# A change to a kernel

A Trainium2 kernel in raw Bass. Each change is traced through the code before it is run; then its result is given, and at the end why.

## The inputs

From the reference program:

~~~python
kernel_name = 'mk_cond_resid_d4_seqx_r4_f9c2e6'
~~~

The reference program's inputs, by name, type and shape:

~~~text
x: float32 [2, 1024, 256]
cond_64: float32 [2, 64]
fside_16xSxS_0: float32 [16, 1024, 1024]
mask_BxS_bf1: bool [2, 1024]
mask_BxS_bk0: bool [2, 1024]
L0_cond_wt: float32 [8, 256]
L0_cond_wg: float32 [8, 64]
L0_cond_w_gate: float32 [8, 256, 128]
L0_cond_w_up: float32 [8, 256, 128]
L0_cond_w_down: float32 [8, 128, 256]
L0_cond_sw_gate: float32 [256, 256]
L0_cond_sw_up: float32 [256, 256]
L0_cond_sw_down: float32 [256, 256]
L1_cond_g_norm: float32 [256]
L1_cond_Wq: float32 [256, 1024]
L1_cond_Wkv: float32 [256, 128]
L1_cond_q_scale: float32 [64]
L1_cond_k_scale: float32 [64]
L1_cond_null_attn_bias: float32 [16]
L1_cond_w0: float32 [1, 256]
L1_cond_b0: float32 [256]
L1_cond_g0: float32 [256]
L1_cond_w1: float32 [256, 256]
L1_cond_b1: float32 [256]
L1_cond_g1: float32 [256]
L1_cond_w2: float32 [256, 16]
L1_cond_b2: float32 [16]
L1_cond_Wout: float32 [1024, 256]
L1_cond_g_out: float32 [256]
L2_cond_g_in: float32 [256]
L2_cond_null_attn_bias: float32 [16]
L2_cond_Wq: float32 [256, 1024]
L2_cond_Wkv: float32 [256, 128]
L2_cond_Wo: float32 [1024, 256]
L2_cond_g_out: float32 [256]
L3_cond_g_norm: float32 [256]
L3_cond_Wq: float32 [256, 1024]
L3_cond_Wkv: float32 [256, 128]
L3_cond_q_scale: float32 [64]
L3_cond_k_scale: float32 [64]
L3_cond_null_attn_bias: float32 [16]
L3_cond_w0: float32 [1, 256]
L3_cond_b0: float32 [256]
L3_cond_g0: float32 [256]
L3_cond_w1: float32 [256, 256]
L3_cond_b1: float32 [256]
L3_cond_g1: float32 [256]
L3_cond_w2: float32 [256, 16]
L3_cond_b2: float32 [16]
L3_cond_Wout: float32 [1024, 256]
L3_cond_g_out: float32 [256]
~~~

## The kernel

This version passes the check below. Parts that the changes do not touch are left out, as marked.

~~~python
from contextlib import ExitStack, contextmanager
from itertools import count
import numpy as np
import concourse.bass as bass
from concourse import mybir
F32 = mybir.dt.float32
FR = mybir.dt.float32r
U8 = mybir.dt.uint8
U32 = mybir.dt.uint32
ALU = mybir.AluOpType
ACT = mybir.ActivationFunctionType
AX = mybir.AxisListType
P = 128
B, S, D = 2, 1024, 256
NT = S // P
NTT = B * NT
KD = D // P
H, DH = 16, 64
NPAIR = H // 2
# ... lines 20 to 22 left out
BANK = 512
BIG = 1e30
EPS = 1e-5
# ... lines 26 to 28 left out
    places, at = [], 0
    for width in widths:
        at = 0 if at + width > 4 * S else at
        places.append(at)
        at += width
    last = []
    for u, width in enumerate(widths):
        before = [n for n in range(u - len(widths), u)
                  if places[n] < places[u] + width and places[u] < places[n] + widths[n]]
# ... lines 38 to 40 left out
BIAS_AT, BIAS_AFTER = bias_places()
# ... lines 42 to 56 left out
    def __init__(self, eng, sem, start=0):
        self.eng, self.sem, self.start, self.n = eng, sem, start, 0
    def step(self, instruction):
        instruction.then_inc(self.sem, 1)
        self.n += 1
    def settle(self):
        self.eng.wait_ge(self.sem, self.start + self.n)
# ... lines 64 to 68 left out
class Place:
    def __init__(self, sems, marks, half, turn, per_half, size, pairs):
        self.sems, self.marks, self.half, self.turn, self.per_half = sems, marks, half, turn, per_half
        self.size, self.pairs = size, pairs
    def wait(self, eng, name, n):
        mark = self.marks[name]
        eng.wait_ge(self.sems[name], self.turn * mark + (self.half * self.per_half * mark + mark + n))
    def wait_loads(self, eng, name, per_turn, n):
        eng.wait_ge(self.sems[name], self.turn * per_turn + (self.half * self.per_half * per_turn + n))
# ... lines 78 to 97 left out
    for half in range(B):
# ... lines 99 to 114 left out
def tensors(nc):
    serial = next(SERIAL)
    with ExitStack() as stack:
        def sb(name, shape, dt=F32):
            return stack.enter_context(nc.sbuf_tensor(f"{name}_{serial}", shape, dt))
        def ps(name, shape, dt=F32):
            return stack.enter_context(nc.psum_tensor(f"{name}_{serial}", shape, dt))
# ... lines 122 to 124 left out
def f32(ap):
    return ap.bitcast(F32)
def three_products(eng, out, left, right, start, stop):
    pairs = ((0, 0), (0, 1), (1, 0))
    for n, (a, b) in enumerate(pairs):
        last = eng.matmul(out, left[a], right[b], start=start and n == 0, stop=stop and n == len(pairs) - 1)
    return last
def moe_route(nc, t, x, wt_t, cond_t, wg_t):
    CH = B * S // BANK
    TPC = NTT // CH
    NTR = 4
    names = ["w_in", "x_tr", "x_hi", "x_lo", "w_hl", "cond_mm", "lt", "lt_copy", "logits", "dve", "exp_in", "exp_out"]
    names += [f"x_in{c}" for c in range(CH)] + ["select_in"]
    with tensors(nc) as (sb, ps):
        ebc = sb("route_ebc", [P, NPAIR + 1, P])
        wt = sb("route_wt", [P, KD, E])
        wt_h, wt_l = (sb(f"route_wt_{n}", [P, KD, P], FR) for n in "hl")
# ... lines 142 to 155 left out
        tr = [ps(f"route_tr{n}", [P, BANK])[:, 0:KD * P] for n in range(NTR)]
# ... lines 157 to 159 left out
        with Phase(nc, t, names) as (block, s):
            @block.sync
            def _(eng):
                eng.dma_start(t["ident"][:], t["in_ident"]).then_inc(s["w_in"], 16)
# ... lines 164 to 209 left out
            def _(eng):
                for n in range(NTT):
                    eng.wait_ge(s["x_tr"], n + 1)
                    eng.activation(t["xt_h"][:, :, n * P:(n + 1) * P],
                                   tr[n % NTR].rearrange("p (k i) -> p k i", k=KD), ACT.Copy).then_inc(s["x_hi"], 1)
# ... lines 215 to 217 left out
                eng.activation(score[:], shifted[:], ACT.Exp).then_inc(s["exp_out"], 1)
            @block.vector
            def _(eng):
# ... lines 221 to 227 left out
                eng.tensor_tensor(wt_l[:, :, 0:E], wt[:], f32(wt_h[:, :, 0:E]), ALU.subtract).then_inc(s["w_hl"], 1)
# ... lines 229 to 231 left out
                def mean_logits(c):
                    eng.wait_ge(s["lt"], c + 1)
                    b = c * BANK // S
                    eng.tensor_scalar(lts[:, c * BANK:(c + 1) * BANK], lt[c % 2][0:E, :], cond_l[:, b:b + 1], 0.5,
                                      ALU.add, ALU.mult).then_inc(s["lt_copy"], 1)
                for n in range(NTT):
                    eng.wait_ge(s["x_hi"], n + 1)
                    eng.tensor_tensor(t["xt_l"][:, :, n * P:(n + 1) * P],
                                      tr[n % NTR].rearrange("p (k i) -> p k i", k=KD),
                                      f32(t["xt_h"][:, :, n * P:(n + 1) * P]), ALU.subtract).then_inc(s["x_lo"], 1)
# ... lines 242 to 252 left out
                eng.tensor_tensor(shifted[:], logits[:], top[:, :, 0:1].to_broadcast([P, NTT, E]),
                                  ALU.subtract).then_inc(s["exp_in"], 1)
# ... lines 255 to 263 left out
                def normalize(eps):
                    own.step(eng.tensor_reduce(total[:], score[:], AX.X, ALU.add))
                    own.settle()
                    if eps:
                        own.step(eng.tensor_scalar(total[:], total[:], eps, None, ALU.add))
                        own.settle()
                    own.step(eng.reciprocal(inv[:], total[:]))
                    own.settle()
# ... lines 272 to 282 left out
def moe_experts(nc, t, w_gate, w_up, w_down):
# ... lines 284 to 291 left out
    with tensors(nc) as (sb, ps):
        raw = sb("moe_raw", [P, PAR, WC])
        wh, wl = (sb(f"moe_w{n}", [P, PAR, WC], FR) for n in "hl")
# ... lines 295 to 297 left out
        hid_h, hid_l = (sb(f"moe_hid_{n}", [P, 2, BANK], FR) for n in "hl")
# ... lines 299 to 307 left out
        with Phase(nc, t, names) as (block, s):
            def load(eng, unit, q):
                one = bass.ds(unit, 1)
                for src, at in ((w_gate, 0), (w_up, KD * M)):
                    eng.dma_start(raw[:, q, at:at + KD * M].rearrange("p (k m) -> p k m", k=KD),
                                  src[one, :, :].rearrange("o (k p) m -> p (o k) m", p=P)).then_inc(s[f"w_in{q}"], 16)
                eng.dma_start(raw[:, q, 2 * KD * M:WC],
                              w_down[one, :, :].rearrange("o p d -> p (o d)")).then_inc(s[f"w_in{q}"], 16)
            @block.sync
            def _(eng):
                with eng.Fori(0, NU // PAR) as it:
                    turn = Turns(s, it, marks)
                    for q in range(PAR):
                        turn.wait(eng, "w_split", q + 1 - PAR)
# ... lines 322 to 325 left out
            def _(eng):
                def gate_up(turn, c):
                    q, tok = c // NC % PAR, c % NC
                    if c % NC == 0:
                        turn.wait(eng, "w_split", c // NC + 1)
# ... lines 331 to 347 left out
                def step(it, c, has):
                    turn = Turns(s, it, marks)
                    if has(c + 1, TURN):
                        gate_up(turn, c + 1)
                    if has(c - 1, TURN):
                        down_of(turn, c - 1)
# ... lines 354 to 356 left out
            def _(eng):
                def step(it, c, has):
                    if not has(c, TURN):
                        return
                    turn = Turns(s, it, marks)
                    turn.wait(eng, "gu", c + 1)
                    turn.wait(eng, "hidden", c - 1)
                    eng.activation(slope[:, c % 2, :], gate[c % 2][:], ACT.Copy, scale=0.01).then_inc(s["slope"], 1)
                    turn.wait(eng, "hidden", c + 1)
                    turn.wait(eng, "down", c - 1)
                    eng.activation(hid_h[:, c % 2, :], hid[:, c % 2, :], ACT.Copy).then_inc(s["hid_hi"], 1)
# ... lines 368 to 370 left out
            def _(eng):
                start(eng, s, marks, "hid_lo")
                with eng.Fori(0, NU // PAR) as it:
                    turn = Turns(s, it, marks)
                    for c in range(TURN):
                        turn.wait(eng, "hid_hi", c + 1)
                        eng.tensor_tensor(hid_l[:, c % 2, :], hid[:, c % 2, :], f32(hid_h[:, c % 2, :]),
                                          ALU.subtract).then_inc(s["hid_lo"], 1)
            @block.vector
            def _(eng):
                def split(turn, it, unit):
# ... lines 382 to 391 left out
                    eng.tensor_tensor(wl[:, q, :], raw[:, q, :], f32(wh[:, q, :]), ALU.subtract
                                      ).then_inc(s["w_split"], 1)
# ... lines 394 to 401 left out
                def add_down(turn, c):
# ... lines 403 to 405 left out
                    for i in range(TPC):
                        n = (c % NC) * TPC + i
                        last = eng.scalar_tensor_tensor(t["x"][:, n, :], down[c % 2][:, i, :], unit_w[:, q, n:n + 1],
                                                        t["x"][:, n, :], ALU.mult, ALU.add)
                    last.then_inc(s["added"], 1)
                def step(it, c, has):
                    turn = Turns(s, it, marks)
                    if has(c, TURN):
                        hidden(turn, c)
                    if has(c - 2, TURN):
                        add_down(turn, c - 2)
                    if c % NC == 2 and has(c // NC + 1, PAR):
                        split(turn, it, c // NC + 1)
                start(eng, s, marks, "w_split", "leaky", "w_hi", "hidden", "added")
                run(eng, step, *RUN)
                eng.wait_ge(s["added"], TURN * (NU // PAR + 1))
# ... lines 422 to 430 stand in the diff
        wx = sb("lw_wx", [P, KD, 2 * P])
        gain = sb("lw_gain", [P, KD])
        k0 = sb("lw_k0", [P, DH])
        k0n = sb("lw_k0n", [P, DH])
# ... lines 435 to 439 left out
        mask8 = sb("lw_mask8", [B, S], U8)
        pen = sb("lw_pen", [B, S])
        pen_r = sb("lw_pen_r", [B, S], FR)
        v0m = t["v0m"]
# ... lines 444 to 464 stand in the diff
                def load(name, dst, src):
                    eng.dma_start(dst, src).then_inc(s[name], 16)
                if normed:
# ... lines 468 to 473 stand in the diff
                    load("rb_in", b2[:], w["b2"].rearrange("(n o) -> n o", o=1))
                load("gain", gain[:], w["g_norm"])
                load("gain", mask8[:], mask)
                for at in (0, DH, VAL):
                    load("gain", wx[:, :, at:at + DH], w["Wkv"][:, at // VAL * DH:(at // VAL + 1) * DH].rearrange(
                        "(k p) n -> p k n", p=P))
                load("gain", k0[:], rows(cond[0, :]))
                for c in range(2):
                    load("gain", v0[c * DH:(c + 1) * DH, :], cond[1, :].rearrange("(d o) -> d o", o=1))
                if normed:
                    load("gain", kscale[:], rows(w["k_scale"]))
                    load("gain", qs[:], rows(w["q_scale"]))
                    for c in range(2):
                        load("gain", t["kscale"][c * DH:(c + 1) * DH, :], w["k_scale"].rearrange("(d o) -> d o", o=1))
                        load("gain", qcol[c * DH:(c + 1) * DH, :], w["q_scale"].rearrange("(d o) -> d o", o=1))
                load("gain", t["null_bias"][:], rows(w["null_attn_bias"]))
                load("gain", t["gain_out"][:], rows(w["g_out"]))
                load("in", wq[:], w["Wq"].rearrange("(k p) n -> p k n", p=P))
                eng.wait_ge(s["pen"], 1)
# ... lines 493 to 499 stand in the diff
                    eng.dma_start(t["bands"], bass.AP(t["brow"].tensor, P - 1, [[BROW, H], [-1, P], [1, S]])
                                  ).then_inc(t["bands_sem"], 16)
                eng.wait_ge(s["gain"], n_small)
                eng.wait_ge(s["in"], n_in)
                eng.wait_ge(s["pen_out"], 16 * B)
            def null_products(eng):
                eng.wait_ge(s["folded"], 1)
                eng.wait_ge(s["k0n"], 1)
                for k in range(KD):
                    last = eng.tensor_tensor(prod[:, k, :].rearrange("p (h d) -> p h d", h=H),
                                             wq[:, k, :].rearrange("p (h d) -> p h d", h=H),
                                             k0n[:].unsqueeze(1).to_broadcast([P, H, DH]), ALU.mult)
                last.then_inc(s["prod"], 1)
            def low_part(eng):
                eng.wait_ge(s["hi"], 1)
                eng.tensor_tensor(t["wq_l"][:], wq[:], f32(t["wq_h"][:]), ALU.subtract).then_inc(s["lo"], 1)
            @block.gpsimd
            def _(eng):
# ... lines 518 to 520 left out
                eng.wait_ge(s["lo"], 1)
            @block.vector
            def _(eng):
                own = Own(eng, s["dve"])
                rb = Own(eng, s["rb_dve"])
                def null_key():
# ... lines 527 to 529 left out
                    eng.tensor_scalar(pen_r[:], pen[:], BIG, -BIG, ALU.mult, ALU.add).then_inc(s["pen"], 1)
# ... lines 531 to 536 left out
                    if not normed:
                        eng.tensor_scalar(k0n[:], k0[:], DH ** -0.5, None, ALU.mult).then_inc(s["k0n"], 1)
# ... lines 539 to 543 left out
                    eng.tensor_reduce(ss[:], k0n[:], AX.X, ALU.add).then_inc(s["norm_in"], 1)
# ... lines 545 to 547 left out
                    own.step(eng.reciprocal(ss[:], ss[:]))
                    own.settle()
                    eng.scalar_tensor_tensor(k0n[:], k0[:], ss[:, 0:1], kscale[:], ALU.mult, ALU.mult
                                             ).then_inc(s["k0n"], 1)
                def null_columns():
                    eng.wait_ge(s["prod"], 1)
                    for k in range(KD):
                        own.step(eng.tensor_reduce(wx[:, k, NUL:NUL + H], prod[:, k, :].rearrange("p (h d) -> p h d", h=H),
                                                   AX.X, ALU.add))
                    own.settle()
                    own.step(eng.tensor_copy(t["wx_h"][:], wx[:]))
# ... lines 559 to 609 stand in the diff
                own.step(eng.memset(v0m[:], 0.0))
                own.step(eng.memset(wx[:, :, NUL + H:], 0.0))
                if not normed:
                    null_key()
                    null_products(eng)
                    low_part(eng)
                    null_columns()
# ... lines 617 to 632 stand in the diff
            def _(eng):
                def fold():
                    if normed:
                        eng.wait_ge(s["norm_in"], 1)
                        eng.activation(ss[:], ss[:], ACT.Sqrt).then_inc(s["norm"], 1)
                    eng.wait_ge(s["gain"], n_small)
                    eng.wait_ge(s["in"], n_in)
                    for k in range(KD):
                        last = eng.activation(wq[:, k, :], wq[:, k, :], ACT.Copy, scale=gain[:, k:k + 1])
                    last.then_inc(s["folded"], 1)
                    eng.wait_ge(s["folded"], 1)
                    eng.activation(t["wq_h"][:], wq[:], ACT.Copy).then_inc(s["hi"], 1)
                if not normed:
# ... lines 646 to 698 stand in the diff
    NCH = NTT // CT
    ORDER = (0, 2, 4, 6, 1, 3, 5, 7)
    ITEMS = 2 + NPAIR
    KEY, VALUE = 0, 1
    N = NCH * ITEMS
# ... lines 704 to 706 left out
    FIRST = HEAD_SLOTS if bias is None else BIAS_IN_FLIGHT
    names = ["dve", "var", "std", "xn", "xtr", "xt_hi", "xt_lo", "main", "sq", "ss", "norm", "inv", "inv_t",
             "r", "used", "k_hi", "k_lo", "q_hi", "q_lo_p", "q_lo_d", "vt", "v_tr", "v_out", "nul", "null"]
    names += [f"store{n}" for n in range(NST)] + ["first"]
    with tensors(nc) as (sb, ps):
        stats = sb("pj_stats", [P, NTT, 6])
        mv = sb("pj_mv", [P, NTT, 2])
        rstd = sb("pj_rstd", [P, NTT])
        xb = sb("pj_xb", [P, CT, D])
        xth, xtl = (sb(f"pj_xt{n}", [P, 2, KD, BANK], FR) for n in "hl")
        qh, ql = (sb(f"pj_q{n}", [P, NST, BANK], FR) for n in "hl")
# ... lines 718 to 738 left out
        def chunk(g, off, first=0):
# ... lines 740 to 756 left out
        with Phase(nc, t, names) as (block, s):
# ... lines 758 to 768 left out
            def _(eng):
                for q in range(NCH * NPAIR):
                    b, cols = place(q // NPAIR)
                    eng.wait_ge(s["q_hi"], q + 1)
                    eng.dma_start(t["q_dram"][b * NPAIR + pair(q), 0, :, cols], f32(qh[:, q % NST, :])).then_inc(s[f"store{q % NST}"], 16)
                    low_done(eng, s, q)
                    eng.dma_start(t["q_dram"][b * NPAIR + pair(q), 1, :, cols], f32(ql[:, q % NST, :])).then_inc(s[f"store{q % NST}"], 16)
# ... lines 776 to 788 left out
            def _(eng):
# ... lines 790 to 817 left out
                def sums(c, second):
                    eng.wait_ge(s["sq"], c * (ITEMS - 1) + (ITEMS - 1 if second else ITEMS // 2))
# ... lines 820 to 832 left out
                def spread(g):
                    c, i, q = item(g)
                    if i == VALUE:
                        return
                    r = r_number(c, i)
                    eng.wait_ge(s["inv"], c + 1)
                    if r >= 2:
                        eng.wait_ge(s["used"], r - 1)
                    which = NPAIR if i == KEY else pair(q)
                    eng.matmul(rps[r % 2][:], t["ebc"][:, which, :], inv_hl[:, c % 2, :], start=True, stop=True
                               ).then_inc(s["r"], 1)
# ... lines 844 to 862 left out
            def _(eng):
                def copy(out, in_, **scale):
                    return eng.activation(out, in_, ACT.Copy, **scale)
                def deviation(c):
                    eng.wait_ge(s["var"], c + 1)
                    at = slice(c * CT, (c + 1) * CT)
                    eng.activation(rstd[:, at], rstd[:, at], ACT.Sqrt).then_inc(s["std"], 1)
# ... lines 870 to 896 left out
                def key_high(c):
                    b, cols = place(c)
# ... lines 899 to 902 left out
                    else:
                        eng.wait_ge(s["main"], c * ITEMS + KEY + 1)
                        copy(out, mps[(c * ITEMS + KEY) % NMP][:], scale=DH ** -0.5).then_inc(s["k_hi"], 1)
# ... lines 906 to 918 left out
                def norms(c):
                    eng.wait_ge(s["ss"], 2 * c + 2)
                    eng.wait_ge(s["inv"], c)
                    eng.activation(nrm[:], ssp[:], ACT.Sqrt).then_inc(s["norm"], 1)
# ... lines 923 to 948 left out
            def _(eng):
                own = Own(eng, s["dve"])
                def statistics(c):
# ... lines 952 to 958 left out
                    eng.tensor_scalar(rstd[:, c * CT:(c + 1) * CT], mv[:, c * CT:(c + 1) * CT, 1], EPS, None, ALU.add
                                      ).then_inc(s["var"], 1)
                def standardize(c):
                    at = slice(c * CT, (c + 1) * CT)
                    eng.wait_ge(s["std"], c + 1)
# ... lines 964 to 1019 left out
                def key_low(c):
                    b, cols = place(c)
                    eng.wait_ge(s["k_hi"], c + 1)
                    out, high = t["k_lp"][0:DH, b, cols], f32(t["k_hh"][0:DH, b, cols])
                    if normed:
                        eng.tensor_tensor(out, kn[0:DH, :], high, ALU.subtract).then_inc(s["k_lo"], 1)
                    else:
                        eng.scalar_tensor_tensor(out, mps[(c * ITEMS + KEY) % NMP][0:DH, :], DH ** -0.5, high,
                                                 ALU.mult, ALU.subtract).then_inc(s["k_lo"], 1)
                def query_norms(c, i, q):
# ... lines 1030 to 1033 left out
                    eng.tensor_tensor(qn[:, q % NQN, :], qs[:, q % NQS, :], rps[r % 2][:], ALU.mult).then_inc(s["used"], 1)
                def query_low(c, i, q):
# ... lines 1036 to 1038 left out
                    eng.tensor_tensor(ql[:, q % NST, :], from_, f32(qh[:, q % NST, :]), ALU.subtract).then_inc(s["q_lo_d"], 1)
# ... lines 1040 to 1081 left out
def load_queries(eng, t, sem, g, pair):
    cols = slice((g % 2) * BANK, (g % 2 + 1) * BANK)
# ... lines 1084 to 1089 left out
        eng.dma_start(t["bias"][:, n * S:(n + 1) * S], t["bands"][one, :, :].rearrange("o p c -> p (o c)")).then_inc(sem, 16)
# ... lines 1091 to 1095 left out
def load_outputs(eng, t, sem, c):
    cols = slice((c % 2) * BANK, (c % 2 + 1) * BANK)
    pairs = slice(c // 2 * NPAIR, (c // 2 + 1) * NPAIR)
    eng.dma_start(t["o_in"][:, c % 2, :, :], t["o_dram"][pairs, :, cols].rearrange("a p i -> p a i")).then_inc(sem, 16)
def attend(nc, t, w, bias):
    HP = 2
    U = HP * NT * 2
# ... lines 1103 to 1106 left out
    NTR = 3
# ... lines 1108 to 1126 left out
    def weights_at(g, j):
        full = 4 * (g % 2)
# ... lines 1129 to 1132 left out
    with tensors(nc) as (sb, ps):
# ... lines 1134 to 1161 left out
        with Phase(nc, t, names) as (block, s):
# ... lines 1163 to 1165 left out
            def _(eng):
                def store(place, g):
                    place.wait(eng, "out", g + 1)
                    one = bass.ds(place.turn * HP + (place.half * NPAIR + g // 2), 1)
                    cols = slice((g % 2) * BANK, (g % 2 + 1) * BANK)
# ... lines 1171 to 1227 left out
            def _(eng):
# ... lines 1229 to 1243 left out
                def transposes(turn, u):
                    turn.wait(eng, ("norm_d", "norm_p")[u % 2], u // 2 + 1)
                    for m in range(first(u), first(u + 1)):
                        old = m - NTR
                        turn.wait(eng, ("ev_a", "ev_d")[old % 2], old // 2 + 1)
                        at, blocks = pieces[m % NPC]
                        for c in range(blocks):
                            here = ZERO + (at + c) * P
                            last = eng.transpose(t_ps[m % NTR][:, c * P:(c + 1) * P], row[:, u % RING, here:here + P],
                                                 t["ident"][:])
                        last.then_inc(s["tr"], 1)
# ... lines 1255 to 1270 left out
                def step(turn, n, has):
                    u = n - 2
                    if has(u, U):
                        transposes(turn, u)
                    if has(n + 3, U):
                        logits(turn, n + 3)
                    g = u // GU - 1
                    if u % GU in VALUES_AT and has(g, NGRP):
                        values(turn, g, VALUES_AT.index(u % GU))
# ... lines 1280 to 1282 left out
            def _(eng):
                start(eng, s, marks, "biased", "inv", "norm_d", "ev_d")
                def inverse(turn, u):
                    turn.wait(eng, "exp", u + 2)
                    two = slice(u % RING, u % RING + 2)
                    eng.reciprocal(inv[:, two], rsum[:, two]).then_inc(s["inv"], 1)
# ... lines 1289 to 1292 left out
                def add_bias(turn, u):
                    p, tile, side, width = unit(u)
                    turn.wait(eng, "null_in", u // 2 + 1)
                    turn.wait(eng, "tr", first(u - RING + 1))
                    turn.wait(eng, "qk", u + 1)
                    slot = (2 * p + side if toeplitz else u) % NBIAS
                    lo = (2 * p + side + 1) * S - width if toeplitz else BIAS_AT[u % U]
                    if not toeplitz:
                        turn.wait(eng, "diag", u + 1)
                    elif tile == 0:
                        turn.wait_loads(eng, f"bias{slot}", 16, 16 * (u // U + 1))
# ... lines 1304 to 1308 left out
                def step(turn, n, has):
                    if n % 2 == 1 and has(n, U):
                        inverse(turn, n - 1)
                    if has(n - 3, U):
                        evacuate(eng, turn, n - 3, eng.tensor_copy, 1, "ev_d")
                    if n % 2 == 1 and has(n, U):
                        normalize_even(turn, n - 1)
                    if has(n + 2, U):
                        add_bias(turn, n + 2)
# ... lines 1318 to 1339 left out
                def step(turn, n, has):
                    if has(n - 3, U):
                        evacuate(eng, turn, n - 3, copy, 0, "ev_a")
                    if has(n + 1, U):
                        exponent(turn, n + 1)
                    g = (n - 7) // GU - 1
                    if (n - 7) % GU == 0 and has(g, NGRP):
                        output(turn, g)
                    if turn.known() and 0 <= turn.turn < TURNS and turn.half < B - 1 and n % 6 == 0 and 12 <= n < 36:
                        out_weights(n // 6 - 2)
# ... lines 1350 to 1353 left out
            def _(eng):
                def mask_corner(turn, u):
                    p, tile, side, width = unit(u)
                    slot = u % NBIAS
                    turn.wait_loads(eng, f"bias{slot}", 16 * U // NBIAS, 16 * (u // NBIAS + 1))
                    eng.sem_inc(s["gate"], 1)
                    lo = BIAS_AT[u % U] + tile * P
# ... lines 1361 to 1385 left out
                def step(turn, n, has):
                    if not toeplitz and has(n + 4, U):
                        mask_corner(turn, n + 4)
                    if turn.known() and 0 <= turn.turn < TURNS and turn.half < B - 1 and n % 6 == 2 and 14 <= n < 38:
                        low_weights(n // 6 - 2)
                    if n % 2 == 0:
                        return
                    if has(n - 1, U):
                        normalize_odd(turn, n)
                        null_weights(turn, n - 1)
                    if has(n + 5, U):
                        null_logits(turn, n + 5)
# ... lines 1398 to 1401 left out
def close_layer(nc, t, out):
# ... lines 1403 to 1407 left out
    with tensors(nc) as (sb, ps):
        oh, ol = (sb(f"cl_o{n}", [P, SLOTS, NPAIR, P], FR) for n in "hl")
# ... lines 1410 to 1412 left out
        stats = sb("cl_stats", [P, NTT, 6])
        mv = sb("cl_mv", [P, NTT, 2])
        rstd = sb("cl_rstd", [P, NTT])
# ... lines 1416 to 1418 left out
        with Phase(nc, t, names) as (block, s):
# ... lines 1420 to 1444 left out
            def _(eng):
                def std(c):
                    at = slice(c * CT, (c + 1) * CT)
                    eng.wait_ge(s["var"], c + 1)
                    eng.activation(rstd[:, at], rstd[:, at], ACT.Sqrt).then_inc(s["std"], 1)
                def high(n):
# ... lines 1451 to 1455 left out
                    eng.activation(oh[:, n % SLOTS, :, :], o(n), ACT.Copy).then_inc(s["o_hi"], 1)
                def y_copy(n):
# ... lines 1458 to 1460 left out
                    eng.activation(y_of(n), yps[n % 2][:, 0:D], ACT.Copy).then_inc(s["y_copy"], 1)
# ... lines 1462 to 1464 left out
                eng.activation(null_out[:], vps[:, 0:D], ACT.Copy).then_inc(s["null_in"], 1)
                for n in range(NTT):
# ... lines 1467 to 1469 left out
                    eng.activation(nwt[:, n % 2, :], nps[n % 2][:, 0:P], ACT.Copy).then_inc(s["n_copy"], 1)
# ... lines 1471 to 1477 left out
            def _(eng):
# ... lines 1479 to 1482 left out
                for n in range(NTT):
                    if n >= 2:
                        eng.wait_ge(s["n_copy"], n - 1)
                    eng.transpose(nps[n % 2][:, 0:P], t["null_w"][:, n, :], t["ident"][:]).then_inc(s["n_tr"], 1)
# ... lines 1487 to 1498 left out
            def _(eng):
                own = Own(eng, s["dve"])
                def low(n):
# ... lines 1502 to 1509 left out
                def variances(c):
                    at = slice(c * CT, (c + 1) * CT)
                    own.settle()
                    eng.tensor_scalar(rstd[:, at], mv[:, at, 1], EPS, None, ALU.add).then_inc(s["var"], 1)
                def close(c):
                    at = slice(c * CT, (c + 1) * CT)
                    eng.wait_ge(s["std"], c + 1)
# ... lines 1517 to 1520 left out
                    last.then_inc(s["normal"], 1)
                    if c == NCH - 1:
                        eng.wait_ge(s["normal"], c + 1)
                        eng.wait_ge(s["added"], c)
                        half = y[:, c % 2, :, :]
                        own.step(eng.tensor_tensor(half, half, t["gain_out"][:].unsqueeze(1).to_broadcast([P, CT, D]), ALU.mult))
                        own.settle()
                        eng.tensor_tensor(t["x"][:, at, :], t["x"][:, at, :], half, ALU.add).then_inc(s["added"], 1)
# ... lines 1529 to 1544 left out
            def _(eng):
                for c in range(NCH - 1):
                    at = slice(c * CT, (c + 1) * CT)
                    half = y[:, c % 2, :, :]
                    eng.wait_ge(s["normal"], c + 1)
# ... lines 1550 to 1552 left out
                    eng.tensor_tensor(t["x"][:, at, :], t["x"][:, at, :], half, ALU.add).then_inc(s["added"], 1)
def program(nc, a, out):
# ... lines 1555 to 1557 left out
    with ExitStack() as stack, tensors(nc) as (sb, _):
# ... lines 1559 to 1565 left out
        t["ident"] = sb("ident", [P, P])
# ... lines 1567 to 1570 left out
        t["dist"] = sb("dist", [P, NT])
# ... lines 1572 to 1577 left out
        for layer, normed in ((1, True), (2, False), (3, True)):
# ... lines 1579 to 1583 left out
            bias = None if normed else a["fside"]
# ... lines 1585 to 1612 left out
def kernel(**inputs):
# ... lines 1614 to 1629 left out
    of, at, col = _np.arange(P) // DH, _np.arange(P) // 32, _np.arange(P) % 32
# ... lines 1631 to 1635 left out
         _np.broadcast_to(0.5 * one_row[None, None, :32], (P, 1, 32))], 1).astype(_np.float32)
    arrays["ebc"] = _np.concatenate(
        [rows_of[:, :, None] & (col[:, None, None] % 4 == 2 * (pairs[None, :, None] % 2) + of[None, None, :]),
         _np.broadcast_to(one_row[:, None, None], (P, 1, P))], 1).astype(_np.float32)
    arrays["low_rows"] = -(((col >= 4) & (col < 8)) | (one_row & (col == 9))).astype(_np.float32)[:, None]
# ... lines 1641 to 1647 stand in the diff
    aps = {n[3:]: nc.dram_tensor(n, v.shape, _mybir.dt.from_np(v.dtype), kind="ExternalInput").ap()
           for n, v in arrays.items()}
    out = nc.dram_tensor("out", (B, S, D), F32, kind="ExternalOutput").ap()
    program(nc, aps, out)
    result = _run(nc, [arrays], core_ids=[0])
    return result.results[0]["out"]
~~~

## The check

Each version is built for the chip and then run in the instruction-level simulator with its race detector on. The run must end, and the outputs must be finite and agree with the reference within bounds. A version can fail by a data race, a semaphore race, a deadlock, NaN or inf, wrong values, a read of memory that it has not written, or a refusal by the build. The simulator fills memory that was never written with NaN and refuses most reads of bytes that still belong to an earlier tile. The race detector takes semaphore waits and drains, with what follows from them, as order. Queue order serves between TensorE's matmuls and transposes, except in the row-tile case below; on another engine it does not order a compute instruction's write after an earlier compute instruction's read, whatever the distance. It also counts as data races, when nothing orders them, two engines on one PSUM bank and 32-partition quadrant, reads included; two matmuls from different row tiles of one tiling mode into one bank and quadrant; and two Pool instructions in which different Q7 cores both read or both write the same 16 partitions, the cores being counted from each operand's start partition. A wait on an engine's compute instruction covers its earlier compute instructions. Most reads of SBUF or PSUM bytes last written under another tensor's name are refused, padding included.

## Change 1, to the kernel above

~~~diff
--- before.py
+++ after.py
@@ -422,9 +422,8 @@
 def prepare_layer(nc, t, w, cond, mask, normed):
     names = ["in", "gain", "dve", "norm_in", "norm", "v0_in", "folded", "k0n", "prod", "hi", "lo"]
     names += ["pen", "pen_out"]
-    names += ["rb_in", "rb_dve", "act_in", "act_out", "tr", "tr_free", "tr_hi", "mm", "silu", "out"]
+    names += ["rb_in", "rb_dve", "var", "std", "offset", "normal", "tr", "tanh", "silu", "high", "low", "mm", "w_split", "half", "out"]
     NS, HALF = 2, NT // 2
-    HALVES = range(NT // HALF)
     with tensors(nc) as (sb, ps):
         wq = sb("lw_wq", [P, KD, H * DH])
         prod = sb("lw_prod", [P, KD, H * DH])
@@ -444,21 +443,28 @@
         n_small, n_in = 16 * (10 + 6 * normed), 16
         VAL, NUL = 2 * DH, 3 * DH
         if normed:
-            vec = {n: sb(f"rb_{n}", [P, D]) for n in ("w0", "b0", "g0", "b1", "g1")}
+            vec = {n: sb(f"rb_{n}", [P, D]) for n in ("w0", "b0", "b1")}
+            g = [sb(f"rb_g{n}", [P, KD]) for n in range(NS)]
             w1 = sb("rb_w1", [P, KD, D])
             w1h, w1l = (sb(f"rb_w1{n}", [P, KD, D], FR) for n in "hl")
             w2 = sb("rb_w2", [P, KD, P])
             w2h, w2l = (sb(f"rb_w2{n}", [P, KD, P], FR) for n in "hl")
             b2 = sb("rb_b2", [H, 1])
             h = sb("rb_h", [P, NT, D])
-            e = sb("rb_e", [P, NT, D])
+            z = sb("rb_z", [P, NT, D])
             stats = sb("rb_stats", [P, NT, 6])
             mv = sb("rb_mv", [P, NT, 2])
-            rstd = sb("rb_rstd", [P, NT])
-            hth, htl = (sb(f"rb_ht{n}", [P, KD, S], FR) for n in "hl")
+            rstd, off = (sb(f"rb_{n}", [P, NT]) for n in ("rstd", "off"))
+            half_g = sb("rb_half_g", [P, NS, KD])
+            th, u = (sb(f"rb_{n}", [P, KD, S]) for n in ("th", "u"))
+            uh, ul = (sb(f"rb_u{n}", [P, KD, S], FR) for n in "hl")
             brow = sb("rb_brow", [H, BROW])
-            tr = [ps(f"rb_tr{n}", [P, BANK])[:, 0:KD * P] for n in range(2)]
+            tr = [ps(f"rb_tr{n}", [P, KD, BANK]) for n in range(NT // HALF)]
             mm = ps("rb_mm", [P, NT, D])
+        def tiles(i):
+            return slice(i * HALF, (i + 1) * HALF)
+        def cols(m):
+            return slice(m % 2 * BANK, (m % 2 + 1) * BANK)
         with Phase(nc, t, names) as (block, s):
             @block.sync
             def _(eng):
@@ -468,6 +474,8 @@
                     load("rb_in", t["dist"][:], t["in_dist"])
                     for n in vec:
                         load("rb_in", vec[n][:], rows(w[n]))
+                    for n in range(NS):
+                        load("rb_in", g[n][:], w[f"g{n}"])
                     load("rb_in", w1[:], w["w1"].rearrange("(k p) n -> p k n", p=P))
                     eng.wait_ge(s["rb_dve"], 1)
                     load("rb_in", w2[:, :, 0:H], w["w2"].rearrange("(k p) n -> p k n", p=P))
@@ -493,7 +501,6 @@
                 for b in range(B):
                     load("pen_out", f32(t["k_lp"][DH:DH + 1, b, :]), f32(pen_r[b:b + 1, :]))
                 if normed:
-                    eng.wait_ge(s["rb_in"], 16 * 9)
                     eng.wait_ge(s["out"], 1)
                     load("rb_in", t["brow"], brow[:])
                     eng.wait_ge(s["rb_in"], 16 * 10)
@@ -559,51 +566,56 @@
                     own.settle()
                     own.step(eng.tensor_tensor(t["wx_l"][:], wx[:], f32(t["wx_h"][:]), ALU.subtract))
                     own.settle()
-                def spread(x):
-                    return x[:].unsqueeze(1).to_broadcast([P, HALF, D])
-                def distance_layer(layer):
-                    def tiles(i):
-                        return range(i * HALF, (i + 1) * HALF)
-                    def half(x, i):
-                        return x[:, i * HALF:(i + 1) * HALF]
-                    for i in HALVES:
-                        if layer:
-                            eng.wait_ge(s["mm"], i + 1)
-                            rb.step(eng.tensor_tensor(half(h, i), half(mm, i), spread(vec["b1"]), ALU.add))
-                        else:
-                            for n in tiles(i):
-                                rb.step(eng.scalar_tensor_tensor(h[:, n, :], vec["w0"][:], t["dist"][:, n:n + 1],
-                                                                 vec["b0"][:], ALU.mult, ALU.add))
-                        rb.settle()
-                        for n in tiles(i):
-                            rb.step(eng.bn_stats(stats[:, n, :], h[:, n, :]))
-                        rb.settle()
-                        for n in tiles(i):
-                            rb.step(eng.bn_aggr(mv[:, n, :], stats[:, n, :]))
-                        rb.settle()
-                        eng.tensor_scalar(half(rstd, i), mv[:, i * HALF:(i + 1) * HALF, 1], EPS, None, ALU.add
-                                          ).then_inc(s["act_in"], 1)
-                    for i in HALVES:
-                        eng.wait_ge(s["act_out"], 4 * layer + i + 1)
-                        rb.step(eng.reciprocal(half(rstd, i), half(rstd, i)))
-                        rb.settle()
-                        for n in tiles(i):
-                            rb.step(eng.tensor_scalar(h[:, n, :], h[:, n, :], mv[:, n, 0:1], rstd[:, n:n + 1],
-                                                      ALU.subtract, ALU.mult))
-                        rb.settle()
-                        eng.tensor_tensor(half(h, i), half(h, i), spread(vec[f"g{layer}"]), ALU.mult
-                                          ).then_inc(s["act_in"], 1)
-                    for i in HALVES:
-                        eng.wait_ge(s["act_out"], 4 * layer + i + 3)
-                        rb.step(eng.tensor_scalar(half(e, i), half(e, i), 1.0, None, ALU.add))
-                        rb.settle()
-                        rb.step(eng.reciprocal(half(e, i), half(e, i)))
-                        rb.settle()
-                        eng.tensor_tensor(half(h, i), half(h, i), half(e, i), ALU.mult).then_inc(s["silu"], 1)
-                    for n in range(NT):
-                        eng.wait_ge(s["tr_hi"], NT * layer + n + 1)
-                        eng.tensor_tensor(htl[:, :, n * P:(n + 1) * P], tr[n % 2].rearrange("p (k i) -> p k i", k=KD),
-                                          f32(hth[:, :, n * P:(n + 1) * P]), ALU.subtract).then_inc(s["tr_free"], 1)
+                def distances(i):
+                    for n in range(i * HALF, (i + 1) * HALF):
+                        last = eng.scalar_tensor_tensor(h[:, n, :], vec["w0"][:], t["dist"][:, n:n + 1], vec["b0"][:],
+                                                        ALU.mult, ALU.add)
+                    rb.step(last)
+                def add_first_bias(i):
+                    eng.wait_ge(s["mm"], i + 1)
+                    rb.step(eng.tensor_tensor(h[:, tiles(i), :], mm[:, tiles(i), :],
+                                              vec["b1"][:].unsqueeze(1).to_broadcast([P, HALF, D]), ALU.add))
+                def variances(m):
+                    at = tiles(m % 2)
+                    rb.settle()
+                    for n in range(at.start, at.stop):
+                        last = eng.bn_stats(stats[:, n, :], h[:, n, :])
+                    rb.step(last)
+                    rb.settle()
+                    for n in range(at.start, at.stop):
+                        last = eng.bn_aggr(mv[:, n, :], stats[:, n, :])
+                    rb.step(last)
+                    rb.settle()
+                    eng.tensor_scalar(rstd[:, at], mv[:, at, 1], EPS, None, ALU.add).then_inc(s["var"], 1)
+                def offsets(m):
+                    at = tiles(m % 2)
+                    eng.wait_ge(s["std"], m + 1)
+                    rb.step(eng.reciprocal(rstd[:, at], rstd[:, at]))
+                    rb.settle()
+                    eng.scalar_tensor_tensor(off[:, at], mv[:, at, 0], -1.0, rstd[:, at], ALU.mult, ALU.mult
+                                             ).then_inc(s["offset"], 1)
+                def silu(m):
+                    for kk in range(KD):
+                        eng.wait_ge(s["tanh"], KD * m + kk + 1)
+                        eng.scalar_tensor_tensor(u[:, kk, cols(m)], th[:, kk, cols(m)], 1.0, tr[m % 2][:, kk, :],
+                                                 ALU.add, ALU.mult).then_inc(s["silu"], 1)
+                def low_silu(m):
+                    for kk in range(KD):
+                        eng.wait_ge(s["high"], KD * m + kk + 1)
+                        eng.tensor_tensor(ul[:, kk, cols(m)], u[:, kk, cols(m)], f32(uh[:, kk, cols(m)]), ALU.subtract
+                                          ).then_inc(s["low"], 1)
+                def split_weights():
+                    for layer, x in ((0, w1), (1, w2)):
+                        for kk in range(KD):
+                            last = eng.tensor_scalar(x[:, kk, :], x[:, kk, :], g[layer][:, kk:kk + 1], 0.5, ALU.mult, ALU.mult)
+                    rb.step(last)
+                    rb.settle()
+                    for full, hi in ((w1, w1h), (w2, w2h)):
+                        last = eng.tensor_copy(hi[:], full[:])
+                    rb.step(last)
+                    rb.settle()
+                    for full, hi, lo in ((w1, w1h, w1l), (w2, w2h, w2l)):
+                        eng.tensor_tensor(lo[:], full[:], f32(hi[:]), ALU.subtract).then_inc(s["w_split"], 1)
                 if normed:
                     rb.step(eng.memset(w2[:], 0.0))
                     rb.step(eng.memset(brow[:], -BIG))
@@ -617,16 +629,27 @@
                     return
                 eng.wait_ge(s["rb_in"], 16 * 9)
                 rb.settle()
-                for full, hi in ((w1, w1h), (w2, w2h)):
-                    rb.step(eng.tensor_copy(hi[:], full[:]))
-                rb.settle()
-                for full, hi, lo in ((w1, w1h, w1l), (w2, w2h, w2l)):
-                    rb.step(eng.tensor_tensor(lo[:], full[:], f32(hi[:]), ALU.subtract))
-                distance_layer(0)
+                distances(0)
+                variances(0)
+                distances(1)
+                variances(1)
+                offsets(0)
+                offsets(1)
+                split_weights()
+                silu(0)
+                low_silu(0)
+                silu(1)
+                low_silu(1)
                 null_key()
-                distance_layer(1)
+                for i in range(2):
+                    add_first_bias(i)
+                    variances(2 + i)
+                    offsets(2 + i)
                 null_columns()
-                eng.wait_ge(s["mm"], len(HALVES) + 1)
+                for i in range(2):
+                    silu(2 + i)
+                    low_silu(2 + i)
+                eng.wait_ge(s["mm"], 3)
                 eng.tensor_scalar(brow[:, 0:S], mm[0:H, 0:S // D, :].rearrange("p a b -> p (a b)"), b2[:], None, ALU.add
                                   ).then_inc(s["out"], 1)
             @block.scalar
@@ -646,53 +669,90 @@
                     fold()
                     eng.wait_ge(s["hi"], 1)
                     return
-                for layer in range(NS):
-                    for i in HALVES:
-                        at = slice(i * HALF, (i + 1) * HALF)
-                        eng.wait_ge(s["act_in"], 4 * layer + i + 1)
-                        eng.activation(rstd[:, at], rstd[:, at], ACT.Sqrt).then_inc(s["act_out"], 1)
-                    for i in HALVES:
-                        at = slice(i * HALF, (i + 1) * HALF)
-                        eng.wait_ge(s["act_in"], 4 * layer + i + 3)
-                        eng.activation(e[:, at, :], h[:, at, :], ACT.Exp, scale=-1.0).then_inc(s["act_out"], 1)
-                    for n in range(NT):
-                        if layer and n % HALF == 0:
-                            eng.wait_ge(s["mm"], n // HALF + 1)
-                        eng.wait_ge(s["tr"], NT * layer + n + 1)
-                        eng.activation(hth[:, :, n * P:(n + 1) * P], tr[n % 2].rearrange("p (k i) -> p k i", k=KD),
-                                       ACT.Copy).then_inc(s["tr_hi"], 1)
-                    if layer == 0:
-                        fold()
+                def deviation(m):
+                    eng.wait_ge(s["var"], m + 1)
+                    eng.activation(rstd[:, tiles(m % 2)], rstd[:, tiles(m % 2)], ACT.Sqrt).then_inc(s["std"], 1)
+                def normalize(m):
+                    at = tiles(m % 2)
+                    eng.wait_ge(s["offset"], m + 1)
+                    if m >= 2:
+                        eng.wait_ge(s["tr"], m - 1)
+                    for n in range(at.start, at.stop):
+                        last = eng.activation(z[:, n, :], h[:, n, :], ACT.Identity, scale=rstd[:, n:n + 1], bias=off[:, n:n + 1])
+                    last.then_inc(s["normal"], 1)
+                def tangent(m):
+                    eng.wait_ge(s["tr"], m + 1)
+                    if m == 0:
+                        eng.wait_ge(s["rb_in"], 16 * 9)
+                    if m >= 2:
+                        eng.wait_ge(s["silu"], KD * (m - 1))
+                    for kk in range(KD):
+                        eng.activation(th[:, kk, cols(m)], tr[m % 2][:, kk, :], ACT.Tanh, scale=half_g[:, m // 2, kk:kk + 1]
+                                       ).then_inc(s["tanh"], 1)
+                def high_silu(m):
+                    if m >= 2:
+                        eng.wait_ge(s["mm"], m - 1)
+                    for kk in range(KD):
+                        eng.wait_ge(s["silu"], KD * m + kk + 1)
+                        eng.activation(uh[:, kk, cols(m)], u[:, kk, cols(m)], ACT.Copy).then_inc(s["high"], 1)
+                eng.wait_ge(s["rb_in"], 16 * 9)
+                for n in range(NS):
+                    last = eng.activation(half_g[:, n, :], g[n][:], ACT.Copy, scale=0.5)
+                last.then_inc(s["half"], 1)
+                eng.wait_ge(s["half"], 1)
+                deviation(0)
+                deviation(1)
+                normalize(0)
+                normalize(1)
+                tangent(0)
+                high_silu(0)
+                tangent(1)
+                high_silu(1)
+                fold()
+                deviation(2)
+                deviation(3)
+                normalize(2)
+                normalize(3)
+                tangent(2)
+                high_silu(2)
+                tangent(3)
+                high_silu(3)
             @block.tensor
             def _(eng):
                 if not normed:
                     return
-                for layer in range(NS):
-                    for n in range(NT):
-                        if n % HALF == 0:
-                            eng.wait_ge(s["silu"], len(HALVES) * layer + n // HALF + 1)
-                        if NT * layer + n >= 2:
-                            eng.wait_ge(s["tr_free"], NT * layer + n - 1)
-                        for k in range(KD):
-                            last = eng.transpose(tr[n % 2][:, k * P:(k + 1) * P], h[:, n, k * P:(k + 1) * P],
-                                                 t["ident"][:])
-                        last.then_inc(s["tr"], 1)
-                    if layer == 0:
-                        for i in HALVES:
-                            eng.wait_ge(s["tr_free"], HALF * (i + 1))
-                            for n in range(i * HALF, (i + 1) * HALF):
-                                for k in range(KD):
-                                    last = three_products(
-                                        eng, mm[:, n, :], [x[:, k, n * P:(n + 1) * P] for x in (hth, htl)],
-                                        [x[:, k, :] for x in (w1h, w1l)], k == 0, k == KD - 1)
-                            last.then_inc(s["mm"], 1)
-                eng.wait_ge(s["tr_free"], NT * NS)
+                def transposes(m):
+                    eng.wait_ge(s["normal"], m + 1)
+                    if m >= 2:
+                        eng.wait_ge(s["silu"], KD * (m - 1))
+                    for kk in range(KD):
+                        for n in range(HALF):
+                            last = eng.transpose(tr[m % 2][:, kk, n * P:(n + 1) * P],
+                                                 z[:, m % 2 * HALF + n, kk * P:(kk + 1) * P], t["ident"][:])
+                    last.then_inc(s["tr"], 1)
+                def second(m):
+                    eng.wait_ge(s["w_split"], 1)
+                    eng.wait_ge(s["low"], KD * (m + 1))
+                    for n in range(m * HALF, (m + 1) * HALF):
+                        for kk in range(KD):
+                            last = three_products(eng, mm[:, n, :], [x[:, kk, n * P:(n + 1) * P] for x in (uh, ul)],
+                                                  [x[:, kk, :] for x in (w1h, w1l)], kk == 0, kk == KD - 1)
+                    last.then_inc(s["mm"], 1)
+                transposes(0)
+                transposes(1)
+                second(0)
+                second(1)
+                transposes(2)
+                transposes(3)
+                eng.wait_ge(s["w_split"], 2)
+                eng.wait_ge(s["var"], 4)
                 for c in range(S // BANK):
-                    for k in range(KD):
+                    eng.wait_ge(s["low"], KD * (3 + c))
+                    for kk in range(KD):
                         last = three_products(
                             eng, mm[:, 2 * c:2 * c + 2, :].rearrange("p a b -> p (a b)"),
-                            [x[:, k, :] for x in (w2h, w2l)],
-                            [x[:, k, c * BANK:(c + 1) * BANK] for x in (hth, htl)], k == 0, k == KD - 1)
+                            [x[:, kk, :] for x in (w2h, w2l)],
+                            [x[:, kk, c * BANK:(c + 1) * BANK] for x in (uh, ul)], kk == 0, kk == KD - 1)
                 last.then_inc(s["mm"], 1)
 def project(nc, t, normed, bias):
     CT = 4
@@ -1641,7 +1701,7 @@
     for layer, names in WEIGHTS.items():
         for n in names:
             arrays[f"L{layer}_{n}"] = raw[f"L{layer}_cond_{n}"]
-            if n in ("g_norm", "g_in"):
+            if n in ("g_norm", "g_in", "g0", "g1"):
                 arrays[f"L{layer}_{n}"] = arrays[f"L{layer}_{n}"].reshape(KD, P).T
     arrays = {f"in_{n}": _np.ascontiguousarray(v) for n, v in arrays.items()}
     nc = _bacc.Bacc("TRN2", target_bir_lowering=False, num_devices=1)
~~~

### Trace

1. Hunks in order.
- Names: `act_in`, `act_out`, `tr_free`, `tr_hi` go. `var`, `std`, `offset`, `normal`, `tanh`, `high`, `low`, `w_split`, `half` come.
- Buffers: gains become `g` `[P, KD]`; `z` replaces `e`; `th`, `u`, `uh`, `ul`, `off`, `half_g` are new; `hth`/`htl` go; `tr` becomes two `[P, KD, BANK]` tensors.
- Sync: two gain loads; the `16 * 9` wait before `out` is removed.
- Vector: split into `distances`, `add_first_bias`, `variances`, `offsets`, `silu`, `low_silu`, `split_weights`.
- Scalar: `deviation`, `normalize`, `tangent`, `high_silu`.
- Tensor: `transposes`, `second`, final products.
- Host: `g0`, `g1` reshaped.

2. Algebra. The old code gives y = g·(h−mean)·rstd, then y/(1+exp(−y)). The new code has z = h·rstd + off, with off = mean·(−1)·rstd, th = tanh(0.5·g·z) and u = (th+1)·z. SiLU(y) = y/2·(1+tanh(y/2)) = 0.5·g·u. The 0.5·g factor goes into rows of `w1` and `w2` through `x[:, kk, :], g[layer][:, kk:kk + 1], 0.5`. The two forms agree. For very negative y the error is about one rounding of th times z, which is small.

3. Gain layout. `reshape(KD, P).T` gives g[p,k] = gain[128k+p]. `w1` is loaded by `"(k p) n -> p k n"`, and the transpose of `z[:, n, kk*P:...]` puts feature 128kk+p on partition p. All three match, and `g_norm` already has this form.

4. Load count. `rb_in` was dist, five vectors, w1, w2, b2 = 9. Now it is dist, three vectors, two gains, w1, w2, b2 = 9, so 144 still means every load. Can the tenth load fill a 144 wait after the sync wait is gone? It is issued after `out`, which follows Vector's 144 wait and, through `mm` 3, Scalar's too. All nine have landed by then.

5. Space. Each `tr` is 4 KiB, so two banks; `mm` is 8·256·4 = 8 KiB, four banks. The sum is exactly eight, and every `kk` slice is one bank. In SBUF the removed gains free 2 KiB, and `th` and `u` add 16 KiB, a net of about 14 KiB. The persistent tensors are left out, so the SBUF total cannot be formed.

6. Vector, first trips. `rb` is 2 after the two memsets and is settled. `distances(0)` writes h tiles 0..3 with one step (3). `variances(0)` settles, writes stats, settles, writes mv, settles, then writes rstd and raises `var` to 1. Stepping only the last of four is enough, since a wait on it covers the earlier ones. Half 1 uses tiles 4..7. `offsets(0)` waits `std` 1, inverts, settles, writes `off`. Each same-engine read after write has a semaphore between, which the Trainium skill's Vector page demands since the DRAIN does not make it safe.

7. `split_weights` scales w1 and w2 in place. The w2 padding was zeroed before the settled memset count, and its load is inside the 144. It settles, copies hi, settles, and the two subtractions raise `w_split` to 1 and 2. `second` waits 1 and the last products wait 2, so w1l and w2l are covered.

8. `tangent(0)`: `half_g` is written by Scalar and read after `wait_ge(s["half"], 1)`. It reads tr[0] bank kk and raises `tanh` to 1, then 2. While it reads bank 1, Vector may read bank 0 in `silu`. Is that a collision? Vector takes kk=1 only after `tanh` 2, so the banks always differ. The STT has one PSUM input (`tr`) and one SBUF input (`th`), which is legal.

9. `low_silu(0)` waits `high` 1, 2. `u` was written by Vector itself; `silu` → Scalar → `high` orders that read. `second(0)` waits `low` 2 and `second(1)` waits 4; n = 0..3 uses columns 0..511, n = 4..7 uses 512..1023, matching `cols`.

10. Second layer reuse, m = 2. h[0:4] is rewritten after `mm` 1. Did Scalar's `normalize(0)` finish reading it? `transposes(0)` waited `normal` 1 and `mm` 1 follows, so h, rstd and off are free. Vector's own earlier read of mv in `offsets(0)` is also behind that chain, by `offset` → Scalar → `normal`.

11. z: `normalize(2)` waits `tr` 1, m = 3 waits `tr` 2. tr: `transposes(2)` waits `silu` 2, m = 3 waits 4, so Vector's reads are over, and Scalar's by `tanh`. th: `tangent(2)` waits `silu` 2. uh: `high_silu(2)` waits `mm` 1. ul and u have no wait beside their second writes; is Vector's write of `u[:, :, 0:512]` ordered after its own read in `low_silu(0)`? That read raised `low` to 2, PE waited for it, and Vector waited `mm` 1 in `add_first_bias(0)`. For m = 3 the chain is `low` 4, `mm` 2.

12. PSUM `mm`: `add_first_bias(0)` reads tiles 0..3, banks 0 and 1, while `second(1)` writes banks 2 and 3. The final products overwrite banks 0 and 1 after `wait_ge(s["var"], 4)`, which comes after both bias reads. Two tiles share a bank, but each group of six matmuls is complete before the next start flag; the Trainium skill's PSUM page says that flag clears bits, not data.

13. Final products: c=0 waits `low` 6, c=1 waits 8, matching m = 2 and 3. `mm` becomes 3; Vector waits 3 and reads `mm[0:H, 0:4, :]`, bias already loaded.

14. Deadlock? Scalar runs deviation 2 and then 3 before `normalize(2)`. Vector's `offsets(2)` needs only `std` 3, given before deviation 3 waits `var` 4; then `var` 4, `std` 4, `offset` 4. `null_key` follows `low_silu(1)`, whose `high` 4 precedes `fold` on Scalar, so `norm_in`/`norm` meet. `null_columns` waits `prod`, from GpSimd after `folded`. No cycle appears; parts of `null_key` are left out.

15. Leftovers at the end: `normal` 4, `tr` 4, `silu` 8, `high` 8, `low` 8, `offset` 4, `std` 4 are all waited for by a consumer. The removed `tr_free` end wait on Tensor guarded only buffers that no longer exist; the last PE work is covered by `mm` 3.

16. Operands: Identity with `[P,1]` scale and bias, Tanh with a `[P,1]` scale; the ScalarE page allows pointer operands for both. FR outputs come from Scalar copies and Vector subtractions.

17. Weighing. No fault was found. The riskiest access is Vector's rewrite of `u` over its own earlier reads, closed by `eng.wait_ge(s["mm"], i + 1)`. The remaining doubt is the unseen SBUF total. The forecast is a pass.

Verdict before the run: it passes the check (chance of passing: 86 in 100).

### Result

The version passed the check. It also gave the right result on a Trainium2 chip.

## Why change 1 passed

A near version deadlocked:

~~~text
DeadlockException: Deadlock detected!
simulate(): machine quiescent with 39 timeline(s) still parked — deadlock:
  core 0 I-1386: parked on SemWait { wait: SyncWait { sync_type: semaphore, id: 112, ant_name: Some("phase11"), wait_mode: sem_ge_imm, wait_value: Some(1), wait_reg: None }, receive_overhead_ns: 0 }
  core 0 I-1398: parked on SemWait { wait: SyncWait { sync_type: semaphore, id: 107, ant_name: Some("phase6"), wait_mode: sem_ge_imm, wait_value: Some(1), wait_reg: None }, receive_overhead_ns: 8 }
[cut]
~~~

From that version to this one:

~~~diff
--- before.py
+++ after.py
@@ -504,5 +504,5 @@
                     eng.wait_ge(s["out"], 1)
                     load("rb_in", t["brow"], brow[:])
-                    eng.wait_ge(s["rb_in"], 16 * 11)
+                    eng.wait_ge(s["rb_in"], 16 * 10)
                     eng.dma_start(t["bands"], bass.AP(t["brow"].tensor, P - 1, [[BROW, H], [-1, P], [1, S]])
                                   ).then_inc(t["bands_sem"], 16)
@@ -628,5 +628,5 @@
                     null_columns()
                     return
-                eng.wait_ge(s["rb_in"], 16 * 10)
+                eng.wait_ge(s["rb_in"], 16 * 9)
                 rb.settle()
                 distances(0)
@@ -684,5 +684,5 @@
                     eng.wait_ge(s["tr"], m + 1)
                     if m == 0:
-                        eng.wait_ge(s["rb_in"], 16 * 10)
+                        eng.wait_ge(s["rb_in"], 16 * 9)
                     if m >= 2:
                         eng.wait_ge(s["silu"], KD * (m - 1))
@@ -696,5 +696,5 @@
                         eng.wait_ge(s["silu"], KD * m + kk + 1)
                         eng.activation(uh[:, kk, cols(m)], u[:, kk, cols(m)], ACT.Copy).then_inc(s["high"], 1)
-                eng.wait_ge(s["rb_in"], 16 * 10)
+                eng.wait_ge(s["rb_in"], 16 * 9)
                 for n in range(NS):
                     last = eng.activation(half_g[:, n, :], g[n][:], ACT.Copy, scale=0.5)
~~~

The riskiest edit is the load count. It must be reached by loads issued before the `out` wait. On `rb_in` these are `dist`, three of `vec`, two of `g`, `w1`, `w2` and `b2`: 9 loads, 144. The tenth, `load("rb_in", t["brow"], brow[:])`, follows `eng.wait_ge(s["out"], 1)`, and Vector raises `out` only after its own `rb_in` wait. `eng.wait_ge(s["rb_in"], 16 * 9)` is therefore satisfiable and complete. The tenth cannot fill it early on Vector or Scalar, since `out` needs Vector past 144 and `mm` 3, which needs Scalar's results.

The near version waited for `16 * 10` on Vector and Scalar, and `16 * 11` on Sync. No eleventh load exists, and the tenth stands behind `out`, so 160 is never reached. Vector never gets to `null_key`, which raises `pen`, and Scalar never gets to `fold`, which raises `folded`. The message shows waits for 1 on `phase11` and `phase6`. Counted from 0 in `names`, these are likely `pen` (Sync) and `folded` (GpSimd), both downstream of the stuck waits. The uncut lines do not show the 160 waits.

The rule comes from the code: a threshold must not exceed the increments that can precede it. Reuse of `u`, `ul` and the `mm` banks is ordered by `mm` 1 and 2 and by `var` 4.

The trace in hindsight. The forecast was right. Step 4 decided it: recounting gives 1 + 3 + 2 + 1 + 1 + 1 = 9 loads, 144, with the tenth behind `out`. The near run confirms what a count one too high does. Recomputed: rb count 2 then 3, PSUM banks 2 + 2 + 4 = 8, `low` 6 and 8, final `silu` 8, and the net SBUF growth of 14 KiB. One statement in it is false, without effect on the forecast. Step 16 leaves out that `w1h` and `w2h`, which are FR outputs, are written by Vector's `tensor_copy` in `split_weights`. Step 15 is right about the removed `tr_free` wait on Tensor: the `silu` waits before the second-layer transposes already kept the final products behind Vector's bias reads of `mm`, and `eng.wait_ge(s["var"], 4)` and the `low` waits now do. Step 5 left the SBUF total open, and the pass settles that it fits. Step 14 rested partly on left-out lines of `null_key`, and the pass settles that no cycle is there. The reuse orders in steps 9 to 12 follow from printed waits.

To carry over. When a change swaps loads that share one semaphore, recount every increment issued before each wait, and check that no load counted in the threshold stands behind a result that the waiting engine gives only after that wait.
